# A change to a kernel

A Trainium2 kernel in raw Bass. Each change is traced through the code before it is run; then its result is given, and at the end why.

## The inputs

From the reference program:

~~~python
kernel_name = 'mk_decoder_preln_d2_seqx_r4_066f32'
~~~

The reference program's inputs, by name, type and shape:

~~~text
x: float32 [2, 512, 256]
ctx_1024: float32 [2, 1024, 256]
mask_Bx1x1xS2_if1: int32 [2, 1, 1, 1024]
L0_attn_norm_w: float32 [256]
L0_attn_r_w1: float32 [32, 256]
L0_attn_r_b1: float32 [32]
L0_attn_r_w2: float32 [3, 32]
L0_attn_r_b2: float32 [3]
L0_attn_in_proj_w: float32 [1160, 256]
L0_attn_conv_w: float32 [640, 4]
L0_attn_conv_b: float32 [640]
L0_attn_dt_bias: float32 [8]
L0_attn_A_log: float32 [8]
L0_attn_D_param: float32 [8]
L0_attn_gnorm_w: float32 [512]
L0_attn_out_proj_w: float32 [256, 512]
L0_xattn_wq: float32 [256, 256]
L0_xattn_bq: float32 [256]
L0_xattn_wk: float32 [256, 256]
L0_xattn_bk: float32 [256]
L0_xattn_wv: float32 [256, 256]
L0_xattn_bv: float32 [256]
L0_xattn_wo: float32 [256, 256]
L0_xattn_bo: float32 [256]
L0_ffn_w_router: float32 [256, 8]
L0_ffn_b_router: float32 [8]
L0_ffn_w1: float32 [8, 256, 512]
L0_ffn_b1: float32 [8, 512]
L0_ffn_w2: float32 [8, 512, 256]
L0_ffn_b2: float32 [8, 256]
L1_attn_proj_q: float32 [8, 256, 128]
L1_attn_proj_k: float32 [256, 128]
L1_attn_proj_v: float32 [256, 128]
L1_attn_proj_o: float32 [8, 256, 128]
L1_xattn_Wq: float32 [256, 256]
L1_xattn_Wkv: float32 [32, 256]
L1_xattn_Wc: float32 [256, 256]
L1_ffn_Wr: float32 [8, 256]
L1_ffn_W1: float32 [8, 256, 1024]
L1_ffn_b1: float32 [8, 1024]
L1_ffn_Wo: float32 [1024, 256]
L1_ffn_bo: float32 [256]
L1_ffn_gamma: float32 [256]
L1_ffn_beta: float32 [256]
~~~

## The kernel

This version passes the check below. Parts that the changes do not touch are left out, as marked.

~~~python
from contextlib import ExitStack
import concourse.bass as bass
from concourse import mybir
ALU = mybir.AluOpType
ACT = mybir.ActivationFunctionType
AX = mybir.AxisListType
F32 = mybir.dt.float32
BF16 = mybir.dt.bfloat16
I32 = mybir.dt.int32
U32 = mybir.dt.uint32
P = 128
B, S, D = 2, 512, 256
T = B * S
# ... lines 14 to 16 left out
KD = D // P
BANK = 512
# ... lines 19 to 40 left out
def inverse_deviations_gpsimd(pool, mhalf, mv, rstd, eps, var_ready, eps_added, rstd_ready):
    for b in range(B):
        tiles = slice(b * TB, (b + 1) * TB)
        pool.wait_ge(var_ready, b + 1)
        pool.tensor_scalar(rstd[:, tiles], mv[:, tiles, 1], eps, None, ALU.add).then_inc(eps_added, 1)
# ... lines 46 to 72 left out
class ExpertWeights:
    EXP = 8
# ... lines 75 to 77 left out
        self.F = 512 if self.first else 1024
# ... lines 79 to 85 left out
    def load_expert(self, eng, e):
        def cut(name):
            return self.A[self.pre + name][bass.ds(e, 1), :, :, :].rearrange("e p k f -> p (e k) f")
        F = self.F
        eng.dma_start(self.W1[:, :, bass.ds(e * F, F)], cut("w1")).then_inc(self.loaded, 16)
# ... lines 91 to 109 left out
def mamba_stage(nc, ctx, sh, A):
    HEADS, HD, DI, DS, TAPS = 8, 64, 512, 64, 4
# ... lines 112 to 115 left out
    PS, X, XN, XT, ident = sh.PS, sh.X, sh.XN, sh.XT, sh.ident
    stage = ExitStack()
    mhalf = sh.mhalf
    def sb(name, shape, dt=F32):
        return stage.enter_context(nc.sbuf_tensor("m_" + name, shape, dt))
    def sem(name):
        return ctx.enter_context(nc.semaphore("m_" + name))
# ... lines 123 to 142 left out
    dtr, ab, sp, dt = (sb(n, [HEADS, T]) for n in ("dtr", "ab", "sp", "dt"))
# ... lines 144 to 148 left out
    XH = area.take([P, MX, T])
    BC = sb("BC", [DS, 2, T])
# ... lines 151 to 154 left out
    E = [sb(f"E{n}", [P, 5 * BANK]) for n in range(2)]
# ... lines 156 to 164 left out
    proj_done, proj_taken = sem("proj_done"), sem("proj_taken")
# ... lines 166 to 187 left out
    with stage, nc.Block() as block:
        @block.sync
        def _(sp_):
            for dst, name in ((nw, "m_nw"), (rw1, "m_rw1"), (rw2, "m_rw2"), (rb1, "m_rb1"),
# ... lines 192 to 195 left out
                sp_.dma_start(dst[tuple(slice(None) for _ in dst.shape)], src).then_inc(small_in, 16)
# ... lines 197 to 200 left out
        def _(pool):
# ... lines 202 to 222 left out
            pool.tensor_tensor(base[:, :, :], base[:, :, :], XN[:, :, :], ALU.add).then_inc(base_ready, 1)
# ... lines 224 to 227 left out
            for n in range(B * MX):
# ... lines 229 to 231 left out
                pool.tensor_tensor(YG[:, m, cols], yt[n % 2], SZ[:, m, cols], ALU.mult).then_inc(yg_ready, 1)
# ... lines 233 to 236 left out
        def _(dve):
            c = Chain(dve, own_v)
            layernorm_vector(dve, c.link, X, XL, st6, mv, rstd, var_ready, rstd_ready, normed)
            for b in range(B):
                tiles = slice(b * TB, (b + 1) * TB)
                dve.wait_ge(squared, (b + 1) * TB)
                dve.tensor_scalar(rr[:, tiles], ms[:, tiles], 1.0 / D, RMS_EPS, ALU.mult, ALU.add).then_inc(ms_ready, 1)
            dve.wait_ge(small_in, 16 * NSMALL)
            for i in range(NT):
                dve.wait_ge(rms_ready, i // TB + 1)
                dve.scalar_tensor_tensor(out=XN[:, i, :], in0=XL[:, i, :], scalar=rms[:, i:i + 1],
                                         in1=nw[:, :], op0=ALU.mult, op1=ALU.mult).then_inc(xn_ready, 1)
# ... lines 249 to 265 left out
            dve.tensor_tensor(lg[:, :, :], lg[:, :, :], mxl[:, :].unsqueeze(2).to_broadcast([P, B, 3]),
                              ALU.subtract).then_inc(lg_ready, 1)
            for n, (what, _, rows, m) in enumerate(convs):
                w = cwbc[:, m, :] if what == "bc" else cwx[:, m, :]
                xc, cv = XC[n % 2], CV[n % 2]
                dve.wait_ge(proj_taken, 2 * (n + 2))
# ... lines 272 to 281 left out
                if n == 1:
# ... lines 283 to 287 left out
                    dve.tensor_scalar(TD[:, 1, :, :], PS[:, 2, NT * HEADS:2 * NT * HEADS].rearrange("p (i h) -> p i h", i=NT),
                                      -1.0, None, ALU.mult).then_inc(td_ready, 1)
# ... lines 290 to 294 left out
            dve.tensor_tensor(pmam[:, :], pr[:, :, 1], pr[:, :, 2], ALU.add).then_inc(pr_ready, 1)
            for n in range(B * TB):
# ... lines 297 to 299 left out
                dve.tensor_tensor(GT[:, b, o:o + P], GT[:, b, o:o + P], tri[:, :], ALU.mult).then_inc(g_ready, 1)
            for i in range(NT):
                dve.wait_ge(xh_mm, i + 1)
                dve.tensor_tensor(XD[:, i, :].rearrange("p (h c) -> p h c", h=HEADS),
                                  PS[:, 6 + i % 2, :].rearrange("p (h c) -> p h c", h=HEADS),
                                  TD[:, 0, i, :].unsqueeze(2).to_broadcast([P, HEADS, HD]),
                                  ALU.mult).then_inc(xd_ready, 1)
# ... lines 307 to 323 left out
            def gate(n):
# ... lines 325 to 330 left out
                dve.scalar_tensor_tensor(out=yt[n // 2 % 2], in0=XH[:, m, cols], scalar=Dv[:, m:m + 1],
                                         in1=PS[:, 2 + (n // 2) % 2, :], op0=ALU.mult, op1=ALU.add).then_inc(yt_ready, 1)
            def mean_squares(b):
                tiles = slice(b * TB, (b + 1) * TB)
                dve.wait_ge(ss_mm, b + 1)
                dve.tensor_scalar(gr[:, tiles], PS[:, 7, tiles], 1.0 / DI, GN_EPS, ALU.mult, ALU.add).then_inc(ms_ready, 1)
            def take_output(b):
# ... lines 338 to 341 left out
                for i in range(b * TB, (b + 1) * TB):
                    dve.wait_ge(out_mm, i + 1)
                    dve.scalar_tensor_tensor(out=X[:, i, :], in0=PS[:, out_bank(i), 0:D], scalar=gr[:, i:i + 1],
                                             in1=base[:, i, :], op0=ALU.mult, op1=ALU.add).then_inc(out_taken, 1)
# ... lines 346 to 358 left out
        def silu_of(act, n):
            if n >= len(convs):
                return
            what, _, rows, m = convs[n]
            bias = cbbc[:, m:m + 1] if what == "bc" else cbx[:, m:m + 1]
            dst = BC if what == "bc" else XH
            act.wait_ge(conv_ready, n + 1)
            act.activation(dst[:, m, :], CV[n % 2][0:rows, :, :], ACT.Silu, bias=bias).then_inc(silu_ready, 1)
        @block.scalar
        def _(act):
# ... lines 369 to 379 left out
            for n, (what, _, rows, m) in enumerate(mtiles):
                for b in range(B):
                    j = 2 * n + b
                    act.wait_ge(proj_done, j + 1)
                    src = PS[0:rows, 4 + j % 4, :]
                    if what == "dt":
                        dst = dtr[:, b * S:(b + 1) * S]
                        act.activation(dst, src, ACT.Identity, bias=hp[:, 0:1]).then_inc(proj_taken, 1)
                    elif what == "z":
                        act.activation(SZ[:, m, b * S:(b + 1) * S], src, ACT.Silu).then_inc(proj_taken, 1)
                    else:
# ... lines 391 to 395 left out
                        act.activation(XC[k % 2][0:rows, b, PAD:PAD + S], src, ACT.Copy).then_inc(proj_taken, 1)
                if what == "dt":
                    act.wait_ge(proj_taken, 2)
# ... lines 399 to 443 left out
        def _(pe):
# ... lines 445 to 447 left out
            for n, (what, col, rows, m) in enumerate(mtiles):
                for b in range(B):
                    j = 2 * n + b
                    pe.wait_ge(xT_ready, KD * B)
                    if j >= 4:
                        pe.wait_ge(proj_taken, j - 3)
# ... lines 454 to 456 left out
                    last.then_inc(proj_done, 1)
# ... lines 458 to 478 left out
            pe.wait_ge(proj_taken, 2 * len(mtiles))
# ... lines 480 to 529 left out
            for n in range(B * HEADS):
                b, h = divmod(n, HEADS)
                half = slice((h % 2) * HD, (h % 2 + 1) * HD)
# ... lines 533 to 557 left out
HEADS, HD = 16, 16
GH = 4
NG = HEADS // GH
UNITS = B * NG
VW = 32
# ... lines 563 to 569 left out
TAIL_ROWS = 3
# ... lines 571 to 573 left out
class Attention:
    LOADS = 7
    def __init__(self, nc, ctx, stage, PS, name, NK, KH, ident, identb):
        def sb(n, shape, dt=F32):
            return stage.enter_context(nc.sbuf_tensor(name + n, shape, dt))
        def sem(n):
            return ctx.enter_context(nc.semaphore(name + n))
        self.PS, self.ident, self.identb = PS, ident, identb
        self.NK, self.KT, self.C, self.KH = NK, NK // P, TB * NK // BANK, KH
# ... lines 583 to 605 left out
    def sync(self, sp, load, between, also=None):
# ... lines 607 to 616 left out
    def tensor(self, pe, between=None, meanwhile=None):
        PS, KT, C = self.PS, self.KT, self.C
        def scores(u, buf, rnd, c, j, first=False):
            qt, half = divmod(c, C // TB)
            if c == 0 and j == 0:
                pe.wait_ge(self.loaded[buf], (rnd + 1) * (16 * self.LOADS))
            if not (first and c == 0 and j < 2):
                pe.wait_ge(self.max_done, u * (GH * C) + (GH * c + j - 1))
            pe.matmul(PS[:, j % 2, :], self.Qs[buf][:, j, qt * P:(qt + 1) * P],
                      self.Ks[buf][:, j % self.KH, half * BANK:(half + 1) * BANK],
                      start=True, stop=True).then_inc(self.s_done, 1)
        def transposed_scores(u, buf, kt, p, first):
            if kt == 0 and p == 0:
                pe.wait_ge(self.q_ready, u * 2 + 2)
            if not (first and kt == 0):
                pe.wait_ge(self.exp_done, u * (2 * KT) + (2 * kt + p - 1))
            for j in (2 * p, 2 * p + 1):
                last = pe.matmul(PS[:, 2 + j, :], self.Ks[buf][:, j % self.KH, kt * P:(kt + 1) * P],
                                 self.Qs[buf][:, j, :], start=True, stop=True)
            last.then_inc(self.st_done, 1)
        def values(u, buf, kt, p, first=False):
            pe.wait_ge(self.exp_done, u * (2 * KT) + (2 * kt + p + 1))
            if kt == 0 and p == 0 and not first:
                pe.wait_ge(self.o_copied, u)
            for j in (2 * p, 2 * p + 1):
                last = pe.matmul(PS[32 * j:32 * j + 32, 6, :], self.Vs[buf][:, kt, j % self.KH, :],
                                 self.E[kt % 2][:, j, :], start=(kt == 0), stop=(kt == KT - 1),
# ... lines 644 to 657 left out
        def step(u, buf, nxt, first=False, last=False):
# ... lines 659 to 665 left out
            for kt in range(KT):
                for p in range(2):
                    if not last and kt > 0:
                        scores(u + 1, (buf + 1) % 3, nxt, kt, 2 * p)
                    transposed_scores(u, buf, kt, p, first)
                    if not last:
                        scores(u + 1, (buf + 1) % 3, nxt, kt, 2 + p if kt == 0 else 2 * p + 1)
                    if kt > 0:
                        values(u, buf, kt - 1, p, first)
                if kt == 1 and not first:
                    output_transposes(u - 1)
                if last:
                    meanwhile(pe, kt, KT)
        for c in range(C):
            for j in range(GH):
# ... lines 681 to 688 left out
    def vector(self, dve, between=None, meanwhile=None):
        PS, C = self.PS, self.C
        def maxima(u, c, heads=range(GH)):
            qt, half = divmod(c, C // TB)
            for j in heads:
                dve.wait_ge(self.s_done, u * (GH * C) + (GH * c + j + 1))
                dve.tensor_reduce(self.mx[:, qt, j, half:half + 1], PS[:, j % 2, :], AX.X,
                                  ALU.max).then_inc(self.max_done, 1)
        def negated(u, first=False):
            dve.wait_ge(self.max_done, (u + 1) * (GH * C))
# ... lines 699 to 706 left out
            dve.tensor_scalar(self.MT[:, :, :, 0], self.m[:, :, :], -1.0, None, ALU.mult).then_inc(self.m_final, 1)
            dve.wait_ge(self.m_final, u * 2 + 2)
            dve.scalar_tensor_tensor(out=self.MT[:, :, :, 1], in0=self.m[:, :, :], scalar=-1.0,
                                     in1=self.MT[:, :, :, 0], op0=ALU.mult,
                                     op1=ALU.subtract).then_inc(self.m_ready, 1)
        def tails(u, buf):
            dve.wait_ge(self.mT_done, u + 1)
            for j in (2, 3):
                last = dve.tensor_copy(self.Qs[buf][TAIL:ROWS, j, :],
                                       PS[32 * j:32 * j + TAIL_ROWS, 7, :].bitcast(BF16)[:, 0:S])
            last.then_inc(self.q_ready, 1)
        def normalise(u):
            src = PS[:, 7, :].rearrange("p (t j c) -> p t j c", t=TB, j=GH)
            dve.wait_ge(self.oT_done, u + 1)
            dve.reciprocal(self.rc[:, :, :], src[:, :, :, HD]).then_inc(self.own, 1)
            dve.wait_ge(self.own, u + 1)
            for qt in range(TB):
                last = dve.tensor_tensor(
                    self.Otok[:, bass.ds(u, 1), qt, :]
                    .rearrange("p u (j c) -> p (u j) c", j=GH),
                    src[:, qt, :, 0:HD], self.rc[:, qt, :].unsqueeze(2).to_broadcast([P, GH, HD]), ALU.mult)
# ... lines 728 to 753 left out
    def scalar(self, act):
        PS, KT = self.PS, self.KT
        def tails(u, buf):
            act.wait_ge(self.mT_done, u + 1)
            for j in (0, 1):
                last = act.activation(self.Qs[buf][TAIL:ROWS, j, :],
                                      PS[32 * j:32 * j + TAIL_ROWS, 7, :].bitcast(BF16)[:, 0:S], ACT.Copy)
            last.then_inc(self.q_ready, 1)
        def copy_output(u, last=False):
# ... lines 763 to 768 left out
        def step(u, buf, nxt, first=False, last=False):
            tails(u, buf)
            for kt in range(KT):
                for p in range(2):
                    act.wait_ge(self.st_done, u * (2 * KT) + (2 * kt + p + 1))
                    if not (first and kt < 2):
                        act.wait_ge(self.av_done, u * (2 * KT) + (2 * kt + p - 3))
                    act.activation(self.E[kt % 2][:, 2 * p:2 * p + 2, :], PS[:, 2 + 2 * p:4 + 2 * p, :],
                                   ACT.Exp, scale=0.25).then_inc(self.exp_done, 1)
                if kt == 0 and not first:
                    copy_output(u - 1)
        self.steps(act, step)
        copy_output(UNITS - 1, last=True)
class Splitter:
    def __init__(self, nc, ctx, space, name, dst, rows, n):
        self.F, self.R = [space[:, i, :] for i in range(2)], [space[:, 2 + i, :] for i in range(2)]
        self.dst, self.rows, self.n = dst, rows, n
        self.f_ready, self.p0_ready, self.r_ready, self.p1_ready, self.p2_ready = (
            ctx.enter_context(nc.semaphore(f"{name}{s}"))
            for s in ("f_ready", "p0_ready", "r_ready", "p1_ready", "p2_ready"))
    def buffer(self, dve, n):
        if n >= 2:
            dve.wait_ge(self.r_ready, n - 1)
        return self.F[n % 2][0:self.rows[n]]
    def scalar(self, act, lo, hi):
        for n in range(lo, hi + 1):
            if n < hi:
                act.wait_ge(self.f_ready, n + 1)
                act.activation(self.dst(n, 0), self.F[n % 2][0:self.rows[n]], ACT.Copy).then_inc(self.p0_ready, 1)
            if n > lo:
# ... lines 799 to 811 stand in the diff
def store_query_tails(sp, q_stack, qtail, done):
    sp.dma_start(q_stack[:, Q_DRAM - TAIL_ROWS:, :, :].rearrange("u r h n -> r u (h n)"),
                 qtail[:, :].unsqueeze(1).to_broadcast([TAIL_ROWS, UNITS, GH * S])).then_inc(done, 16)
def store_parts(sp, stack, order, parts, b, done):
    groups = NG // KD
    for slot, part in enumerate(order):
        for g in range(groups):
            dst = stack[b * NG:(b + 1) * NG, slot * HD:(slot + 1) * HD, :, :]
            dst = dst.rearrange("(m g) d h n -> g (d h) m n", m=KD)[g]
            src = parts(part)[g * GH * HD:(g + 1) * GH * HD, :, :]
            sp.dma_start(dst, src).then_inc(done, 16)
def load_unit(sp, at, q_stack, k_stack, values):
    def load(u, buf):
        for dst, src, runs in ((at.Ks[buf], k_stack, K_RUNS), (at.Qs[buf], q_stack, Q_RUNS)):
            for r, row in enumerate(runs):
                lo, hi = STACK_RUNS[r], STACK_RUNS[r + 1]
                sp.dma_start(dst[lo:hi, :, :], src[bass.ds(u, 1), row:row + hi - lo, :, :]
                             .rearrange("u r h n -> r (u h) n")).then_inc(at.loaded[buf], 16)
        sp.dma_start(at.Vs[buf][:, :, :, :],
                     values[:, bass.ds(u, 1), :, :, :].rearrange("p u t h c -> p (u t) h c")).then_inc(at.loaded[buf], 16)
    return load
class OutputProjection:
    def __init__(self, at, sh, sem, w, w_in, w_loads):
        self.at, self.sh, self.w, self.w_in, self.w_loads = at, sh, w, w_in, w_loads
        self.o_placed, self.oT_done, self.oT_ready, self.out_mm, self.out_taken = (
            sem("po_" + n) for n in ("o_placed", "oT_done", "oT_ready", "out_mm", "out_taken"))
    @staticmethod
    def bank(i):
# ... lines 840 to 849 left out
    def project(self, pe, tiles):
        for i in tiles:
# ... lines 852 to 855 left out
            for k in range(KD):
                last = pe.matmul(self.sh.PS[:, self.bank(i), 0:D], self.sh.XT[:, k, i * P:(i + 1) * P],
                                 self.w[:, k, :], start=(k == 0), stop=(k == KD - 1))
            last.then_inc(self.out_mm, 1)
    def tensor_meanwhile(self, pe, kt, KT):
        if kt == KT // 4:
            self.transposes(pe, 0)
        for n in range(2):
            if kt == KT // 2 + n:
# ... lines 865 to 868 left out
    def vector(self, dve, b):
        sh = self.sh
        dve.wait_ge(self.at.o_normed, (b + 1) * NG)
        dve.tensor_copy(sh.XN[:, b * TB:(b + 1) * TB, :].rearrange("p t (g c) -> p g t c", g=NG),
                        self.at.Otok[:, b * NG:(b + 1) * NG, :, :]).then_inc(self.o_placed, 1)
        for k in range(KD):
            dve.wait_ge(self.oT_done, b * KD + k + 1)
            dve.tensor_copy(sh.XT[:, k, b * S:(b + 1) * S], sh.PS[:, k, :]).then_inc(self.oT_ready, 1)
        for i in range(b * TB, (b + 1) * TB):
            dve.wait_ge(self.out_mm, i + 1)
            dve.tensor_tensor(sh.X[:, i, :], sh.X[:, i, :], sh.PS[:, self.bank(i), 0:D],
                              ALU.add).then_inc(self.out_taken, 1)
class Norm:
    def __init__(self, nc, ctx, stage, sh, name, eps=1e-05):
        def sb(n, shape):
            return stage.enter_context(nc.sbuf_tensor(name + n, shape, F32))
        self.sh, self.eps = sh, eps
        self.st6, self.mv, self.rstd = sb("st6", [P, NT, 6]), sb("mv", [P, NT, 2]), sb("rstd", [P, NT])
        self.own, self.var_ready, self.eps_added, self.rstd_ready, self.xn_ready, self.xT_done, self.xT_ready = (
            ctx.enter_context(nc.semaphore(name + n))
# ... lines 889 to 898 left out
    def scalar(self, act):
        for g in range(KD * B):
            b, k = divmod(g, KD)
            act.wait_ge(self.xT_done, g + 1)
            act.activation(self.sh.XT[:, k, b * S:(b + 1) * S], self.sh.PS[:, g, :], ACT.Copy).then_inc(self.xT_ready, 1)
def cross_stage(nc, ctx, sh, A):
    NK = 1024
    PS, X, XN, XT = sh.PS, sh.X, sh.XN, sh.XT
    stage = ExitStack()
    def sb(name, shape, dt=F32):
        return stage.enter_context(nc.sbuf_tensor("c_" + name, shape, dt))
    def sem(name):
        return ctx.enter_context(nc.semaphore("c_" + name))
# ... lines 912 to 914 left out
    VB = sb("VB", [P, UNITS, NK // P, GH, VW])
    at = Attention(nc, ctx, stage, PS, "c_a", NK, GH, sh.ident, sh.identb)
    ctxT = area.take([P, KD, B * NK])
    wq, wk, wv = (area.take([P, KD, D]) for _ in range(3))
    bq, bk = area.take([P, KD]), area.take([P, KD])
    bv = area.take([P, D])
    maski = at.E[0][:, :, :].rearrange("p j s -> p (j s)").bitcast(I32).rearrange("p (b n) -> p b n", b=B)
    ind = area.take([P, B, NK])
    ktc = area.take([TAIL_ROWS, 2])
    otok = at.Otok[0:TAIL_ROWS, :, :, :].rearrange("r u t c -> r (u t c)").bitcast(BF16)
    ktail = otok[:, 0:B * NK].rearrange("r (b n) -> r b n", b=B)
    KP = [area.take([P, B, KD, NK], BF16) for _ in range(3)]
    QP = [area.take([P, KD, T], BF16) for _ in range(3)]
    q_stack = nc.dram_tensor("c_q_stack", [UNITS, Q_DRAM, GH, S], BF16, kind="Internal").ap()
    k_stack = nc.dram_tensor("c_k_stack", [UNITS, K_DRAM, GH, NK], BF16, kind="Internal").ap()
    small_in, wv_in, wo_in, mask_in = (sem(n) for n in ("small_in", "wv_in", "wo_in", "mask_in"))
    ctx_in = [sem(f"ctx_in{b}") for b in range(B)]
    NSMALL = 6
    proj_done, proj_taken = sem("proj_done"), sem("proj_taken")
    ind_ready, tail_ready, tail_stored = sem("ind_ready"), sem("tail_ready"), sem("tail_stored")
    k_stored = [sem(f"k_stored{b}") for b in range(B)]
    q_stored = [sem(f"q_stored{b}") for b in range(B)]
    v_ones, xb_ready, qtail_set = sem("v_ones"), sem("xb_ready"), sem("qtail_set")
    NKC = B * KD * 2
    NV = B * NK // P
    NQC = B * KD
# ... lines 941 to 946 stand in the diff
            return KP[part][:, b, m, half * BANK:(half + 1) * BANK]
        b, m = divmod(n, KD)
        return QP[part][:, m, b * S:(b + 1) * S]
    sp_l = Splitter(nc, ctx, at.E[1][:, :, :], "c_s", dst, [P] * (NKC + NQC), NKC + NQC)
    projection = OutputProjection(at, sh, sem, wo, wo_in, 2)
    with stage, nc.Block() as block:
        @block.sync
        def _(sp):
            for d, name in ((wq, "c_wq"), (bq, "c_bq"), (wk, "c_wk"), (bk, "c_bk"), (ktc, "c_ktc"), (bv, "c_bv")):
                sp.dma_start(d[tuple(slice(None) for _ in d.shape)], A[name]).then_inc(small_in, 16)
            sp.dma_start(maski, A["mask"].unsqueeze(0).to_broadcast([P, B, NK])).then_inc(mask_in, 16)
            for b in range(B):
                sp.dma_start(ctxT[:, :, b * NK:(b + 1) * NK], A["ctxT"][:, :, b * NK:(b + 1) * NK]).then_inc(ctx_in[b], 16)
            sp.dma_start(wv[:, :, :], A["c_wv"]).then_inc(wv_in, 16)
            sp.dma_start(wo[:, :, :], A["c_wo"]).then_inc(wo_in, 16)
            sp.dma_start(bo[:, :], A["c_bo"]).then_inc(wo_in, 16)
            sp.wait_ge(qtail_set, 2)
            store_query_tails(sp, q_stack, at.qtail, tail_stored)
            sp.wait_ge(tail_ready, B)
            for b in range(B):
                for h in range(GH):
                    sp.dma_start(k_stack[b * NG:(b + 1) * NG, K_DRAM - TAIL_ROWS:, h, :].rearrange("u r n -> r u n"),
                                 ktail[:, b, :].unsqueeze(1).to_broadcast([TAIL_ROWS, NG, NK])).then_inc(tail_stored, 16)
            for b in range(B):
                sp.wait_ge(sp_l.p2_ready, (b + 1) * KD)
                store_parts(sp, q_stack, Q_ROWS, lambda part: QP[part][:, :, b * S:(b + 1) * S], b, q_stored[b])
            def store_k(b):
                sp.wait_ge(sp_l.p2_ready, NQC + (b + 1) * NKC // B)
# ... lines 975 to 987 stand in the diff
                weights.load_expert(sp, e)
        @block.gpsimd
        def _(pool):
            pool.memset(at.qtail[:, :], 0.0).then_inc(qtail_set, 1)
            nm.gpsimd(pool)
            pool.wait_ge(qtail_set, 1)
            pool.tensor_scalar(at.qtail[:, :], at.qtail[:, :], sh.query_tail[:, 0:1], None,
                               ALU.add).then_inc(qtail_set, 1)
            pool.wait_ge(qtail_set, 2)
            for g in range(UNITS):
                last = pool.memset(VB[:, g, :, :, HD:VW], 1.0)
            last.then_inc(v_ones, 1)
            sp_l.gpsimd(pool, 0, NKC + NQC)
            pool.wait_ge(wo_in, 32)
            pool.wait_ge(nm.xn_ready, B)
            for i in range(NT):
                last = pool.tensor_tensor(X[:, i, :], X[:, i, :], bo[:, :], ALU.add)
            last.then_inc(xb_ready, 1)
        @block.vector
# ... lines 1007 to 1039 stand in the diff
        @block.scalar
        def _(act):
            nm.scalar(act)
            sp_l.scalar(act, 0, NQC + NKC)
            act.wait_ge(sp_l.p2_ready, NQC + NKC)
            at.scalar(act)
        @block.tensor
# ... lines 1047 to 1083 stand in the diff
            projection.tensor(pe)
def shared_kv_stage(nc, ctx, sh, A):
    H, DK = 8, 128
    UN = B * H
    G = UN * TB
    LAG = 3
    STEPS = G + 2 * TB + LAG + 1
    def output_part(g):
        v, m = divmod(g - LAG, TB)
        return v - 1, m
    def projection_part(g):
        v, i = divmod(g - LAG - 1, TB)
        return v - 2, i
    PS, X, XN, XT = sh.PS, sh.X, sh.XN, sh.XT
    stage = ExitStack()
    def sb(name, shape, dt=F32):
        return stage.enter_context(nc.sbuf_tensor("s_" + name, shape, dt))
    def sem(name):
        return ctx.enter_context(nc.semaphore("s_" + name))
    nm = Norm(nc, ctx, stage, sh, "s_n")
    wq, wo = sb("wq", [P, H, KD, DK]), sb("wo", [P, H, D])
    wk, wv = sb("wk", [P, KD, DK]), sb("wv", [P, KD, DK])
    KTr, V = sb("KT", [P, T]), sb("V", [P, NT, DK])
    QT = [sb(f"QT{n}", [P, S]) for n in range(2)]
    NPB = LAG + 2
    Pr = [sb(f"Pr{n}", [P, S]) for n in range(NPB)]
# ... lines 1110 to 1119 left out
    with stage, nc.Block() as block:
        @block.sync
        def _(sp):
            sp.dma_start(wk[:, :, :], A["s_wk"]).then_inc(wkv_in, 16)
            sp.dma_start(wv[:, :, :], A["s_wv"]).then_inc(wkv_in, 16)
            sp.dma_start(wq[:, :, :, :], A["s_wq"]).then_inc(wq_in, 16)
# ... lines 1126 to 1129 left out
        def _(pool):
            nm.gpsimd(pool)
            for g in range(G):
# ... lines 1133 to 1135 left out
                pool.tensor_scalar(Pn[g % NPB][:, :], Pr[g % NPB][:, :], rs[:, g % NPB:g % NPB + 1], None,
                                   ALU.mult).then_inc(pn_ready, 1)
        @block.vector
        def _(dve):
# ... lines 1140 to 1146 left out
            def maximum(g):
# ... lines 1148 to 1152 left out
                dve.tensor_scalar(nmx[:, g % NPB:g % NPB + 1], mx[:, g % NPB:g % NPB + 1], -1.0, None,
                                  ALU.mult).then_inc(nmx_ready, 1)
# ... lines 1155 to 1159 left out
            def take_transposes(g):
                n, qt = divmod(g, TB)
# ... lines 1162 to 1166 left out
            def take_output(b):
                for bank in range(2):
                    dve.wait_ge(y_mm, (b + 1) * H)
                    i = b * TB + 2 * bank
                    dve.tensor_tensor(X[:, i:i + 2, :], X[:, i:i + 2, :],
                                      PS[:, 6 + bank, :].rearrange("p (i d) -> p i d", i=2),
                                      ALU.add).then_inc(y_taken, 1)
# ... lines 1174 to 1184 left out
        def _(act):
# ... lines 1186 to 1200 left out
            for g in range(STEPS):
                n, qt = divmod(g, TB)
# ... lines 1203 to 1214 left out
        def _(pe):
# ... lines 1216 to 1218 left out
            for b in range(B):
                for k in range(KD):
                    last = pe.matmul(PS[:, 4 + b, :], wk[:, k, :], XT[:, k, b * S:(b + 1) * S],
                                     start=(k == 0), stop=(k == KD - 1))
                last.then_inc(kv_mm, 1)
            for i in range(0, NT, 2):
# ... lines 1225 to 1227 left out
                for j in range(2):
                    for k in range(KD):
                        last = pe.matmul(PS[:, 4 + n % 4, j * DK:(j + 1) * DK], XT[:, k, (i + j) * P:(i + j + 1) * P],
                                         wv[:, k, :], start=(k == 0), stop=(k == KD - 1))
# ... lines 1232 to 1236 left out
            def query_part(n, k):
                b, h = divmod(n, H)
                if n >= 1 and k == 0:
                    pe.wait_ge(q_ready, n)
                last = pe.matmul(PS[:, 4, :], wq[:, h, k, :], XT[:, k, b * S:(b + 1) * S],
# ... lines 1242 to 1244 left out
            def scores(g):
                n, qt = divmod(g, TB)
# ... lines 1247 to 1269 left out
            def project(n, i):
                b, h = divmod(n, H)
# ... lines 1272 to 1282 left out
            for g in range(STEPS):
                n, qt = divmod(g, TB)
# ... lines 1285 to 1296 left out
class Context:
    def __init__(self, nc, ctx, A):
        def sb(n, shape):
            return ctx.enter_context(nc.sbuf_tensor("ctx_" + n, shape, F32))
        NK = A["h_ctxT"].shape[2]
        self.NKT = NK // P
        self.ctxT = sb("T", [P, KD, NK])
        self.w = sb("w", [P, KD, 2 * HD])
        self.kv = sb("kv", [P, self.NKT, 2 * HD])
        self.rows = nc.dram_tensor("ctx_rows", [NK, 2 * HD], F32, kind="Internal").ap()
        self.loaded, self.mm, self.ready, self.stored = (
            ctx.enter_context(nc.semaphore("ctx_" + n)) for n in ("loaded", "mm", "ready", "stored"))
        self.A = A
    def load(self, sp):
        sp.dma_start(self.w[:, :, :], self.A["h_wkv"]).then_inc(self.loaded, 16)
        sp.dma_start(self.ctxT[:, :, :], self.A["h_ctxT"]).then_inc(self.loaded, 16)
    def tensor(self, pe, bank):
        pe.wait_ge(self.loaded, 32)
        for t in range(self.NKT):
            for k in range(KD):
                last = pe.matmul(bank[:, t * 2 * HD:(t + 1) * 2 * HD], self.ctxT[:, k, t * P:(t + 1) * P],
                                 self.w[:, k, :], start=(k == 0), stop=(k == KD - 1), skip_group_check=True)
        last.then_inc(self.mm, 1)
    def vector(self, dve, bank):
        dve.wait_ge(self.mm, 1)
        dve.tensor_copy(self.kv[:, :, :], bank.rearrange("p (t c) -> p t c", t=self.NKT)).then_inc(self.ready, 1)
    def store(self, sp):
        sp.wait_ge(self.ready, 1)
        sp.dma_start(self.rows.rearrange("(t p) c -> p t c", p=P), self.kv[:, :, :]).then_inc(self.stored, 16)
def hard_cross_stage(nc, ctx, sh, A):
    NK = 1024
    PS, X, XN, XT = sh.PS, sh.X, sh.XN, sh.XT
    stage = ExitStack()
    def sb(name, shape, dt=F32):
        return stage.enter_context(nc.sbuf_tensor("h_" + name, shape, dt))
    def sem(name):
        return ctx.enter_context(nc.semaphore("h_" + name))
    nm = Norm(nc, ctx, stage, sh, "h_n")
    wc = sb("wc", [P, KD, D])
    VB = sb("VB", [P, UNITS, TB, 1, VW])
    at = Attention(nc, ctx, stage, PS, "h_a", S, 1, sh.ident, sh.identb)
    ctxT = sh.context.ctxT
    wq = sb("wq", [P, KD, D])
    QF = sb("QF", [P, KD, T])
    QP = [sb(f"QP{n}", [P, KD, T], BF16) for n in range(3)]
    KP = [sb(f"KP{n}", [HD, B, S], BF16) for n in range(3)]
    ktail = sb("ktail", [TAIL_ROWS, S], BF16)
    ktc = sb("ktc", [TAIL_ROWS, 1])
# ... lines 1345 to 1347 left out
    GM = sb("GM", [P, NT, 2 * HD])
    q_stack = nc.dram_tensor("h_q_stack", [UNITS, Q_DRAM, GH, S], BF16, kind="Internal").ap()
# ... lines 1350 to 1353 left out
    kT_mm, v_ones, v_ready, qtail_set = (sem(n) for n in ("kT_mm", "v_ones", "v_ready", "qtail_set"))
    tail_zero, tail_ready, tail_stored = (sem(n) for n in ("tail_zero", "tail_ready", "tail_stored"))
# ... lines 1356 to 1358 left out
    NQC = B * KD
    def dst(n, part):
        if n < NQC:
            b, m = divmod(n, KD)
            return QP[part][:, m, b * S:(b + 1) * S]
        return KP[part][:, n - NQC, :]
    LATER = 2
    spl = Splitter(nc, ctx, at.E[1][:, :, :], "h_s", dst, [P] * NQC + [HD] * B, NQC + B)
    projection = OutputProjection(at, sh, sem, wc, wc_in, 1)
    with stage, nc.Block() as block:
        @block.sync
        def _(sp):
            sp.dma_start(ktc[:, :], A["h_ktc"]).then_inc(small_in, 16)
            sp.dma_start(wq[:, :, :], A["h_wq"]).then_inc(w_in, 16)
# ... lines 1373 to 1375 left out
            def spread(rows, src):
                return rows[:, :, 0, :].rearrange("u r n -> r u n"), src.unsqueeze(1).to_broadcast([src.shape[0], rows.shape[0], S])
            sp.wait_ge(tail_ready, 1)
            d, src = spread(k_stack[:, K_DRAM - TAIL_ROWS:, :, :], ktail[:, :])
            sp.dma_start(d, src).then_inc(tail_stored, 16)
            for b in range(B):
                sp.wait_ge(spl.p2_ready, (b + 1) * KD)
                store_parts(sp, q_stack, Q_ROWS, lambda part: QP[part][:, :, b * S:(b + 1) * S], b, q_stored[b])
            def store_k(b):
                sp.wait_ge(spl.p2_ready, NQC + b + 1)
                for slot, part in enumerate(K_ROWS):
                    d, src = spread(k_stack[b * NG:(b + 1) * NG, slot * HD:(slot + 1) * HD, :, :], KP[part][:, b, :])
                    sp.dma_start(d, src).then_inc(k_stored[b], 16)
            def rest():
                store_k(1)
                sp.wait_ge(k_stored[1], 16 * len(K_ROWS))
                sp.wait_ge(q_stored[1], 16 * Q_STORES)
                sp.wait_ge(v_ready, B)
# ... lines 1394 to 1398 left out
            at.sync(sp, load_unit(sp, at, q_stack, k_stack, VB), rest)
        @block.gpsimd
        def _(pool):
            nm.gpsimd(pool)
            pool.memset(VB[:, :, :, :, :], 1.0).then_inc(v_ones, 1)
            pool.memset(at.qtail[:, :], 0.0).then_inc(qtail_set, 1)
            pool.wait_ge(qtail_set, 1)
            pool.wait_ge(v_ones, 1)
            pool.tensor_scalar(at.qtail[:, :], at.qtail[:, :], sh.query_tail[:, 0:1], None,
                               ALU.add).then_inc(qtail_set, 1)
            pool.memset(ktail[:, :], 0.0).then_inc(tail_zero, 1)
            pool.wait_ge(small_in, 16)
            pool.wait_ge(tail_zero, 1)
            pool.wait_ge(qtail_set, 2)
            pool.tensor_scalar(ktail[:, :], ktail[:, :], ktc[:, 0:1], None, ALU.add).then_inc(tail_ready, 1)
            pool.wait_ge(tail_ready, 1)
            spl.gpsimd(pool, 0, NQC)
            pool.wait_ge(sh.context.stored, 16)
            def find(b):
                for i in range(b * TB, (b + 1) * TB):
                    pool.wait_ge(row_ready, i + 1)
                    pool.indirect_dma_start(out=GM[:, i, :], out_offset=None, in_=sh.context.rows,
                                            in_offset=bass.IndirectOffsetOnAxis(ap=row[:, i:i + 1], axis=0),
                                            ).then_inc(found[b], 16)
            find(0)
            spl.gpsimd(pool, NQC, NQC + 1)
            find(1)
            spl.gpsimd(pool, NQC + 1, NQC + 2)
        @block.vector
        def _(dve):
            nm.vector(dve)
# ... lines 1430 to 1435 stand in the diff
                dve.wait_ge(sc_mm, i + 1)
                dve.max(top[:, i, :], PS[:, bank:bank + 2, :]).then_inc(top_ready, 1)
                dve.wait_ge(top_ready, i + 1)
                dve.max_index(idx[:, i, :], top[:, i, :],
                              PS[:, bank:bank + 2, :].rearrange("p h n -> p (h n)")).then_inc(idx_ready, 1)
                dve.wait_ge(idx_ready, i + 1)
                dve.tensor_scalar(row[:, i:i + 1], idx[:, i, 0:1], float(b * NK), None, ALU.add).then_inc(row_ready, 1)
            def take_found(b):
                dve.wait_ge(kT_mm, b + 1)
                dve.tensor_copy(spl.buffer(dve, NQC + b), PS[0:HD, 7, :]).then_inc(spl.f_ready, 1)
# ... lines 1446 to 1451 stand in the diff
            take_found(0)
            for i in range(TB + LATER, NT):
                best(i)
            at.vector(dve, between=lambda: take_found(1), meanwhile=lambda: projection.vector(dve, 0))
            projection.vector(dve, 1)
        @block.scalar
        def _(act):
            nm.scalar(act)
            for n in range(NQC):
                b, m = divmod(n, KD)
                act.wait_ge(spl.f_ready, n + 1)
                act.activation(QF[:, m, b * S:(b + 1) * S], spl.F[n % 2], ACT.Copy).then_inc(qf_ready, 1)
                spl.scalar(act, n, n + 1)
            spl.scalar(act, NQC, NQC + 1)
            spl.scalar(act, NQC + 1, NQC + 2)
            act.wait_ge(spl.p2_ready, NQC + B)
            at.scalar(act)
        @block.tensor
        def _(pe):
            nm.tensor(pe)
            pe.wait_ge(w_in, 16)
            pe.wait_ge(nm.xT_ready, KD * B)
            for n in range(NQC):
                b, m = divmod(n, KD)
                for k in range(KD):
                    last = pe.matmul(PS[:, 4 + n, :], wq[:, k, m * P:(m + 1) * P], XT[:, k, b * S:(b + 1) * S],
                                     start=(k == 0), stop=(k == KD - 1))
                last.then_inc(qf_mm, 1)
            def context_scores(i):
# ... lines 1481 to 1484 left out
                for half in range(2):
                    for k in range(KD):
                        c0 = b * NK + half * BANK
                        last = pe.matmul(PS[:, 2 * (i % 2) + half, :], QF[:, k, i * P:(i + 1) * P],
                                         ctxT[:, k, c0:c0 + BANK], start=(k == 0), stop=(k == KD - 1))
                last.then_inc(sc_mm, 1)
            def found_keys(b):
                pe.wait_ge(found[b], 16 * TB)
                pe.wait_ge(spl.f_ready, NQC + b)
                for i in range(TB):
                    last = pe.transpose(PS[0:HD, 7, i * P:(i + 1) * P], GM[:, b * TB + i, 0:HD], sh.ident[:, :])
# ... lines 1496 to 1502 left out
            def between():
                found_keys(1)
                pe.wait_ge(spl.f_ready, NQC + B)
            at.tensor(pe, between=between, meanwhile=projection.tensor_meanwhile)
            projection.tensor(pe)
def experts_stage(nc, ctx, sh, A, layer):
    first = layer == 0
    weights = sh.weights[layer]
    EXP, F, KF, pre = weights.EXP, weights.F, weights.KF, weights.pre
    NB1 = F // BANK
    PS, X, XN, XT = sh.PS, sh.X, sh.XN, sh.XT
    stage = ExitStack()
    def sb(name, shape, dt=F32):
        return stage.enter_context(nc.sbuf_tensor(pre + name, shape, dt))
    def sem(name):
        return ctx.enter_context(nc.semaphore(pre + name))
# ... lines 1519 to 1522 left out
    B1 = sb("B1", [P, EXP * F])
# ... lines 1524 to 1532 left out
    before = sb("before", [P, NT + 1, EXP])
# ... lines 1534 to 1542 left out
    Hs = [sb(f"H{n}", [P, F]) for n in range(2)]
# ... lines 1544 to 1571 left out
    def rows(t):
        return bass.ds(t * P, P)
    with stage, nc.Block() as block:
        @block.sync
        def _(sp):
# ... lines 1577 to 1580 left out
            sp.dma_start(B1[:, :], A[pre + "b1"].to_broadcast([P, EXP * F])).then_inc(b_in, 16)
# ... lines 1582 to 1587 left out
            def load(t, p):
                if not known_below(t, 2):
                    sp.wait_ge(xsT_mm, t - 1)
                sp.dma_start(Xs[p][:, :], xs[rows(t), :]).then_inc(xs_in[p], 16)
            def step(t, p):
# ... lines 1593 to 1595 left out
                sp.dma_start(ys[rows(t), :], Ys[p][:, :]).then_inc(stored[p], 16)
# ... lines 1597 to 1610 left out
        def _(pool):
# ... lines 1612 to 1619 left out
            if not first:
# ... lines 1621 to 1623 left out
                for i in range(NT):
                    last = pool.tensor_tensor(XN[:, i, :], XN[:, i, :], B2[:, :], ALU.add)
# ... lines 1626 to 1640 left out
        def _(dve):
# ... lines 1642 to 1659 left out
            if first:
                dve.tensor_tensor(lg[:, :, :], lg[:, :, :], top[:, :, 0:1].to_broadcast([P, NT, EXP]),
                                  ALU.subtract).then_inc(lg_ready, 1)
# ... lines 1663 to 1694 left out
            def hidden(t, p):
# ... lines 1696 to 1700 left out
                dve.tensor_tensor(Hs[p][:, :], PS[:, b0:b0 + NB1, :].rearrange("p h n -> p (h n)"),
                                  B1[:, bass.ds(e * F, F)], ALU.add).then_inc(h_sum, 1)
# ... lines 1703 to 1719 left out
            if first:
                for i in range(NT):
                    dve.wait_ge(gathered[i // TB], 16 * TB)
                    dve.scalar_tensor_tensor(out=X[:, i, :], in0=YG[:, i, :], scalar=prob[:, i:i + 1],
                                             in1=X[:, i, :], op0=ALU.mult, op1=ALU.add).then_inc(xb_ready, 1)
# ... lines 1725 to 1787 left out
        def _(pe):
# ... lines 1789 to 1825 left out
            def transpose_h(t, p):
# ... lines 1827 to 1832 left out
                for k in range(KF):
                    bank = 5 + p if first else 5 + k // TB
# ... lines 1835 to 1865 left out
def layouts(np, I):
# ... lines 1867 to 1872 left out
    def rows(v):
# ... lines 1874 to 1952 left out
def decoder(nc, A, out, stages=None):
    ctx = ExitStack()
    with ctx:
        sh = Shared()
        sh.PS = ctx.enter_context(nc.psum_tensor("PS", [P, 8, BANK], F32))
        sh.X = ctx.enter_context(nc.sbuf_tensor("X", [P, NT, D], F32))
        sh.XN = ctx.enter_context(nc.sbuf_tensor("XN", [P, NT, D], F32))
        sh.XT = ctx.enter_context(nc.sbuf_tensor("XT", [P, KD, T], F32))
        sh.mhalf = ctx.enter_context(nc.sbuf_tensor("mhalf", [P, NT], F32))
        sh.zero = ctx.enter_context(nc.sbuf_tensor("zero", [P, D], F32))
        sh.ident = ctx.enter_context(nc.sbuf_tensor("ident", [P, P], F32))
        sh.identb = ctx.enter_context(nc.sbuf_tensor("identb", [P, P], BF16))
        sh.query_tail = ctx.enter_context(nc.sbuf_tensor("query_tail", [TAIL_ROWS, 1], F32))
        sh.area = ctx.enter_context(nc.sbuf_tensor("area", [P, AREA], F32))
# ... lines 1967 to 1989 left out
~~~

## The check

Each version is built for the chip and then run in the instruction-level simulator with its race detector on. The run must end, and the outputs must be finite and agree with the reference within bounds. A version can fail by a data race, a semaphore race, a deadlock, NaN or inf, wrong values, a read of memory that it has not written, or a refusal by the build. The simulator fills memory that was never written with NaN and refuses most reads of bytes that still belong to an earlier tile.

## Change 1, to the kernel above

~~~diff
--- before.py
+++ after.py
@@ -799,13 +799,15 @@
                 act.wait_ge(self.r_ready, n)
                 act.activation(self.dst(n - 1, 1), self.R[(n - 1) % 2][0:self.rows[n - 1]],
                                ACT.Copy).then_inc(self.p1_ready, 1)
+    def rest(self, dve, n):
+        f, r = self.F[n % 2][0:self.rows[n]], self.R[n % 2][0:self.rows[n]]
+        dve.wait_ge(self.p0_ready, n + 1)
+        if n >= 2:
+            dve.wait_ge(self.p2_ready, n - 1)
+        dve.tensor_tensor(r, f, self.dst(n, 0), ALU.subtract).then_inc(self.r_ready, 1)
     def gpsimd(self, pool, lo, hi):
         for n in range(lo, hi):
-            f, r = self.F[n % 2][0:self.rows[n]], self.R[n % 2][0:self.rows[n]]
-            pool.wait_ge(self.p0_ready, n + 1)
-            if n >= 2:
-                pool.wait_ge(self.p2_ready, n - 1)
-            pool.tensor_tensor(r, f, self.dst(n, 0), ALU.subtract).then_inc(self.r_ready, 1)
+            r = self.R[n % 2][0:self.rows[n]]
             pool.wait_ge(self.p1_ready, n + 1)
             pool.tensor_tensor(self.dst(n, 2), r, self.dst(n, 1), ALU.subtract).then_inc(self.p2_ready, 1)
 K_STORES, Q_STORES = 2 * len(K_ROWS), 2 * len(Q_ROWS)
@@ -941,6 +943,10 @@
     def k_chunk(n):
         n -= NQC
         return n // 4, n // 2 % 2, n % 2
+    outputs = [("split", n) for n in range(NQC)]
+    for b in range(B):
+        outputs += [("split", NQC + b * NKC // B + c) for c in range(NKC // B)]
+        outputs += [("v", b * NV // B + t) for t in range(NV // B)]
     def dst(n, part):
         if n >= NQC:
             b, m, half = k_chunk(n)
@@ -975,13 +981,14 @@
                 store_parts(sp, k_stack, K_ROWS, lambda part: KP[part][:, b, :, :], b, k_stored[b])
             def rest():
                 store_k(1)
+                sp.wait_ge(proj_taken, NV)
                 sp.wait_ge(k_stored[1], 16 * K_STORES)
                 sp.wait_ge(q_stored[1], 16 * Q_STORES)
             store_k(0)
             sp.wait_ge(tail_stored, 16 * (1 + B * GH))
             sp.wait_ge(k_stored[0], 16 * K_STORES)
             sp.wait_ge(q_stored[0], 16 * Q_STORES)
-            sp.wait_ge(proj_taken, NV)
+            sp.wait_ge(proj_taken, NV // B)
             weights = sh.weights[0]
             at.sync(sp, load_unit(sp, at, q_stack, k_stack, VB), rest, also=lambda u: weights.load_expert(sp, u))
             for e in range(2):
@@ -1007,33 +1014,40 @@
         def _(dve):
             nm.vector(dve)
             dve.wait_ge(small_in, 16 * NSMALL)
-            for n in range(NQC):
-                b, m = divmod(n, KD)
-                dve.wait_ge(proj_done, n + 1)
+            def masks():
+                dve.wait_ge(mask_in, 16)
+                dve.tensor_scalar(ind[:, :, :], maski, 0.0, None, ALU.not_equal).then_inc(ind_ready, 1)
+                dve.wait_ge(ind_ready, 1)
+                for b in range(B):
+                    dve.tensor_scalar(ktail[:, b, :], ind[0:TAIL_ROWS, b, :], ktc[:, 0:1], ktc[:, 1:2], ALU.mult,
+                                      ALU.add).then_inc(tail_ready, 1)
+            for j, (what, n) in enumerate(outputs):
+                dve.wait_ge(proj_done, j + 1)
+                bank = PS[:, 4 + j % 4, :]
+                if what == "v":
+                    if n == 0:
+                        dve.wait_ge(v_ones, 1)
+                    b, kt = divmod(n, NK // P)
+                    dve.tensor_tensor(VB[:, b * NG:(b + 1) * NG, kt, :, 0:HD],
+                                      bank[:, 0:D].rearrange("p (g h c) -> p g h c", g=NG, h=GH),
+                                      bv[:, :].rearrange("p (g h c) -> p g h c", g=NG, h=GH),
+                                      ALU.add).then_inc(proj_taken, 1)
+                    continue
                 f = sp_l.buffer(dve, n)
-                dve.tensor_scalar(f, PS[:, 4 + n % 4, :], bq[:, m:m + 1], None, ALU.add).then_inc(sp_l.f_ready, 1)
-            dve.wait_ge(mask_in, 16)
-            dve.tensor_scalar(ind[:, :, :], maski, 0.0, None, ALU.not_equal).then_inc(ind_ready, 1)
-            dve.wait_ge(ind_ready, 1)
-            for b in range(B):
-                dve.tensor_scalar(ktail[:, b, :], ind[0:TAIL_ROWS, b, :], ktc[:, 0:1], ktc[:, 1:2], ALU.mult,
-                                  ALU.add).then_inc(tail_ready, 1)
-            for n in range(NQC, NQC + NKC):
-                b, m, half = k_chunk(n)
-                dve.wait_ge(proj_done, n + 1)
-                f = sp_l.buffer(dve, n)
-                dve.scalar_tensor_tensor(out=f, in0=PS[:, 4 + n % 4, :], scalar=bk[:, m:m + 1],
-                                         in1=ind[:, b, half * BANK:(half + 1) * BANK], op0=ALU.add,
-                                         op1=ALU.mult).then_inc(sp_l.f_ready, 1)
-            dve.wait_ge(v_ones, 1)
-            for t in range(NV):
-                n = NQC + NKC + t
-                b, kt = divmod(t, NK // P)
-                dve.wait_ge(proj_done, n + 1)
-                dve.tensor_tensor(VB[:, b * NG:(b + 1) * NG, kt, :, 0:HD],
-                                  PS[:, 4 + n % 4, 0:D].rearrange("p (g h c) -> p g h c", g=NG, h=GH),
-                                  bv[:, :].rearrange("p (g h c) -> p g h c", g=NG, h=GH),
-                                  ALU.add).then_inc(proj_taken, 1)
+                if n < NQC:
+                    m = n % KD
+                    dve.tensor_scalar(f, bank, bq[:, m:m + 1], None, ALU.add).then_inc(sp_l.f_ready, 1)
+                else:
+                    if n == NQC:
+                        masks()
+                    b, m, half = k_chunk(n)
+                    dve.scalar_tensor_tensor(out=f, in0=bank, scalar=bk[:, m:m + 1],
+                                             in1=ind[:, b, half * BANK:(half + 1) * BANK], op0=ALU.add,
+                                             op1=ALU.mult).then_inc(sp_l.f_ready, 1)
+                if j > 0 and outputs[j - 1][0] == "split":
+                    sp_l.rest(dve, n - 1)
+                if outputs[j + 1][0] == "v":
+                    sp_l.rest(dve, n)
             dve.wait_ge(xb_ready, 1)
             at.vector(dve, meanwhile=lambda: projection.vector(dve, 0))
             projection.vector(dve, 1)
@@ -1047,37 +1061,30 @@
         def _(pe):
             nm.tensor(pe)
             pe.wait_ge(small_in, 16 * NSMALL)
-            NF = NQC + NKC
-            def bank_free(j):
-                if 4 <= j < NF + 4:
-                    pe.wait_ge(sp_l.f_ready, j - 3)
-                elif j >= NF + 4:
-                    pe.wait_ge(proj_taken, j - 3 - NF)
-            for n in range(NQC):
-                b, m = divmod(n, KD)
-                if m == 0:
+            for j, (what, n) in enumerate(outputs):
+                bank = PS[:, 4 + j % 4, :]
+                if j >= 4:
+                    before, o = outputs[j - 4]
+                    pe.wait_ge(proj_taken if before == "v" else sp_l.f_ready, o + 1)
+                if what == "v":
+                    if n == 0:
+                        pe.wait_ge(wv_in, 16)
+                    for k in range(KD):
+                        last = pe.matmul(bank[:, 0:D], ctxT[:, k, n * P:(n + 1) * P], wv[:, k, :],
+                                         start=(k == 0), stop=(k == KD - 1))
+                elif n < NQC:
+                    b, m = divmod(n, KD)
                     pe.wait_ge(nm.xT_ready, KD * (b + 1))
-                bank_free(n)
-                for k in range(KD):
-                    last = pe.matmul(PS[:, 4 + n % 4, :], wq[:, k, m * P:(m + 1) * P], XT[:, k, b * S:(b + 1) * S],
-                                     start=(k == 0), stop=(k == KD - 1))
-                last.then_inc(proj_done, 1)
-            for n in range(NQC, NF):
-                b, m, half = k_chunk(n)
-                pe.wait_ge(ctx_in[b], 16)
-                bank_free(n)
-                for k in range(KD):
+                    for k in range(KD):
+                        last = pe.matmul(bank, wq[:, k, m * P:(m + 1) * P], XT[:, k, b * S:(b + 1) * S],
+                                         start=(k == 0), stop=(k == KD - 1))
+                else:
+                    b, m, half = k_chunk(n)
+                    pe.wait_ge(ctx_in[b], 16)
                     c0 = b * NK + half * BANK
-                    last = pe.matmul(PS[:, 4 + n % 4, :], wk[:, k, m * P:(m + 1) * P], ctxT[:, k, c0:c0 + BANK],
-                                     start=(k == 0), stop=(k == KD - 1))
-                last.then_inc(proj_done, 1)
-            pe.wait_ge(wv_in, 16)
-            for t in range(NV):
-                j = NF + t
-                bank_free(j)
-                for k in range(KD):
-                    last = pe.matmul(PS[:, 4 + j % 4, 0:D], ctxT[:, k, t * P:(t + 1) * P], wv[:, k, :],
-                                     start=(k == 0), stop=(k == KD - 1))
+                    for k in range(KD):
+                        last = pe.matmul(bank, wk[:, k, m * P:(m + 1) * P], ctxT[:, k, c0:c0 + BANK],
+                                         start=(k == 0), stop=(k == KD - 1))
                 last.then_inc(proj_done, 1)
             pe.wait_ge(proj_taken, NV)
             at.tensor(pe, meanwhile=projection.tensor_meanwhile)
@@ -1430,6 +1437,9 @@
             for n in range(NQC):
                 dve.wait_ge(qf_mm, n + 1)
                 dve.tensor_copy(spl.buffer(dve, n), PS[:, 4 + n, :]).then_inc(spl.f_ready, 1)
+                if n > 0:
+                    spl.rest(dve, n - 1)
+            spl.rest(dve, NQC - 1)
             def best(i):
                 b = i // TB
                 bank = 2 * (i % 2)
@@ -1446,6 +1456,7 @@
                 for g in range(NG):
                     last = dve.tensor_copy(VB[:, b * NG + g, :, 0, 0:HD], GM[:, b * TB:(b + 1) * TB, HD:2 * HD])
                 last.then_inc(v_ready, 1)
+                spl.rest(dve, NQC + b)
             for i in range(TB + LATER):
                 best(i)
             dve.wait_ge(v_ones, 1)
~~~

### Trace

1. The hunks in order.
 - `Splitter`: a new `rest(dve, n)` takes over the first subtraction (F, dst part 0 -> R, `r_ready`). `gpsimd` keeps only the second subtraction.
 - `cross_stage`: a new list `outputs`.
 - Sync queue: `proj_taken` is waited at `NV // B` before the loads, and at `NV` inside `rest`.
 - Vector queue: one loop over `outputs`, with `masks`, `buffer`, `rest` and the V additions into `VB`.
 - Tensor queue: one loop over `outputs`, banks 4 to 7, with `f_ready` or `proj_taken` freeing a bank.
 - `hard_cross_stage`: `spl.rest` after each query copy, once after the loop, and once in `take_found`.

2. Constants: B=2, KD=2, NK=1024. Then NQC=4, NKC=8, NV=16. `outputs` has 28 entries: j 0-3 are splits 0-3, j 4-7 splits 4-7, j 8-15 v 0-7, j 16-19 splits 8-11, j 20-27 v 8-15. The lookup `outputs[j + 1]` happens only for a split, since v entries `continue`. The last split is at j=19, so the index never leaves the list.

3. Does every split get exactly one `rest`, in order?
 - j=0: none. j=1: rest(0). j=2: rest(1). j=3: rest(2). j=4: rest(3).
 - j=7: the previous entry is a split, so rest(6); the next is v, so rest(7).
 - j=16: the previous entry is v and the next a split, so none. j=17: rest(8). j=19: rest(10), rest(11).

 All twelve occur once, ascending, which matches the counts that `r_ready` users assume.

4. Can `buffer` block its own queue? It waits `r_ready >= n - 1`, which is met by rest(n-2). At n=2 it needs rest(0), issued at j=1. At n=4 it needs rest(2), issued at j=3. At n=8 it needs rest(6), issued at j=7. At n=9 it needs 8, that is rest(7), also from j=7. The instruction that raises the count always precedes the wait.

5. Can rest(n) wait on something that needs a later Vector instruction? It waits `p0_ready >= n + 1` and `p2_ready >= n - 1`. The scalar queue at trip n does p0(n) after `f_ready >= n + 1`, then p1(n-1) after `r_ready >= n`.
 - For rest(7) at j=7: p0(7) needs f 8, already issued, and p1(5), which needs r 6. p2_ready >= 6 is p2(5), which needs p1(5). Met.
 - p1(7) then comes only at trip 8, after f_ready 9, which lies behind the eight v entries. Those need `wv_in`, `v_ones` and PE outputs.
 - Pool raises `v_ones` before `sp_l.gpsimd`, and sync issues the wv DMA before its waits. Nothing closes a cycle.
 - rest(11): p2_ready >= 10 needs p1(9), scalar trip 10. Met. Final p1(11) needs r 12. Met.

6. Is each access ordered?
 - rest(n) reads F written on the same engine, where the Trainium skill's VectorE page says the DRAIN after every DVE op does not make a same-engine read-after-write safe. `dve.wait_ge(self.p0_ready, n + 1)` closes it: the scalar read of F came after `f_ready`, so the write has completed. The same wait covers dst part 0.
 - R is overwritten after p2(n-2), and pool waited `p1_ready` for n-2 before that, so both readers are finished.
 - Pool no longer waits on p0 or reads F. Its read of R rests on `p1_ready >= n + 1`, whose activation came after `r_ready >= n + 1`.
 - F reuse: r_ready n-1 follows p0_ready n-1, so the scalar reader is finished too.

7. Operands: `tensor_tensor` with fp32 and bf16 SBUF inputs and fp32 output, all starting at partition 0 (`[0:self.rows[n]]`, KP tiles from partition 0). The inputs share a quadrant, so the two-input hang condition does not arise.

8. Tensor loop, bank reuse.
 - j=4 waits f_ready 1. j=8 waits f_ready 5, from split 4 in bank 4. j=12 waits proj_taken 1, from v 0. j=16 waits proj_taken 5, from v 4. j=20 waits f_ready 9. j=27 waits proj_taken 12, from v 11.
 - Bank 4 + j % 4 agrees on both engines, and `proj_done` is j + 1 on both.
 - V tiles n 0-7 read ctxT columns 0-1023, after the `ctx_in[0]` wait at j=4. Tiles 8-15 read columns 1024-2047, after `ctx_in[1]` at j=16.
 - `xT_ready` is waited per split below 4. At the end, `proj_taken` at NV plus the earlier f_ready waits cover every bank read before attention.

9. `masks` runs at n=4, before the first use of `ind`; it waits `mask_in` and `ind_ready`. Its tail writes feed sync's `tail_ready` wait. No cycle: sync waits there with all needed DMAs already issued. `buffer` before it only waits. `maski` lies in E[0] and the splitter in E[1], so they are apart. `v_ones` is waited at v 0, before any VB addition.

10. The early load: sync now passes at `proj_taken >= 8`. Only the Vector queue increments it, in order, so 8 means v 0-7 are done: `VB[:, 0:4, kt, ...]` for all eight kt. Units 0-3 read exactly those groups. v 8-15 write groups 4-7, different bytes. Units from 4 on need `rest`, which now has `sp.wait_ge(proj_taken, NV)`. The body of `Attention.sync` is left out; `rest` already carried the `k_stored[1]` wait for the same units, so its place must precede unit 4.
 Could the early loads overwrite live data? Ks, Qs and Vs are not shown aliasing ctxT, wv or KP. The aliases printed use E[0], E[1] and Otok. E is written by Exp only after the scalar queue's `p2_ready` wait for 12, and Otok is guarded by `tail_stored`. Where the expert weights lie and when `also` first runs is left out, so no finding rests on it.

11. Hard stage, queries. The scalar queue here does p0(n), waits r n+1, then p1(n) before f n+2. Vector: copy 0; copy 1, rest(0); copy 2 (r 1), rest(1); copy 3 (r 2), rest(2) needing p2 1; rest(3) needing p2 2. Pool reaches `spl.gpsimd(pool, 0, NQC)` after waits on memsets and `small_in` only. p2(1) needs p1(1), which needs r 2, already issued. The QF copy of F[0] precedes p0(0) on the scalar queue, and copy 2 waits beyond it.

12. Hard stage, keys. take_found(0): buffer(4) needs r 3; rest(4) needs p0 5 and p2 3. Pool finishes p2(3) before it stands in `find`. take_found(1): buffer(5) needs r 4; rest(5) needs p0 6 and p2 4. take_found(0) needs neither p2(4) nor find(1), and take_found(1) comes after the last `best` call, so pool sitting in find(1) for `row_ready` cannot block the `best` calls. The scalar queue needs f 6, then r 6, then p2 6 before `at.scalar`, all produced by take_found(1) and pool. PE's `between` waits only f_ready 6, raised before rest(5).

13. Weighing: counts, banks and cross-queue order close in both stages, and arithmetic is the same subtraction in fp32. The riskiest new access is the DMA of VB for early units while V additions for batch 1 still run; `b, kt = divmod(n, NK // P)` with the wait at `NV // B` closes it, together with `proj_taken >= NV` in `rest`. The residue is the omitted body of `Attention.sync` and the weights' placement. The forecast is a pass.

Verdict before the run: it passes the check (chance of passing: 86 in 100).

### Result

The version passed the check.

## Why change 1 passed

A near version failed with a data race:

~~~text
RaceCondition: Single-core race (core 0)
READ(c_aE1) without proper synchronization with prior op WRITE(c_aE1) which is DVE instruction #244, but this READ is only synchronized with DVE instructions through #243.
Prior Instruction I-1621 : DVE TensorTensor wait:S[c_sp2_ready]>=6 out=[dt.float32@c_aE1_set+1536:[[2048, 128], [1, 512]]] in=[dt.float32@c_aE1_set+512:[[2048, 128], [1, 512]], dt.bfloat16@area_set+17420:[[34320, 128], [1, 512]]] op=AluOpType.subtract  update:S[c_sr_ready]++1
[cut]
~~~

From that version to this one:

~~~diff
--- before.py
+++ after.py
@@ -1045,7 +1045,7 @@
                                              in1=ind[:, b, half * BANK:(half + 1) * BANK], op0=ALU.add,
                                              op1=ALU.mult).then_inc(sp_l.f_ready, 1)
-                if n > 0:
+                if j > 0 and outputs[j - 1][0] == "split":
                     sp_l.rest(dve, n - 1)
-                if outputs[j + 1][0] == "v" or n == NQC + NKC - 1:
+                if outputs[j + 1][0] == "v":
                     sp_l.rest(dve, n)
             dve.wait_ge(xb_ready, 1)
~~~

The place where this could most easily break is the step from V outputs back to splits. At j=7 the next entry is `v`, so `rest(7)` runs there. At j=16 (n=8) the previous entry is `v`, and `if j > 0 and outputs[j - 1][0] == "split":` keeps `rest(7)` from running again. Each residual is thus computed once, and `r_ready >= n + 1` means exactly that rest(n) is done.

The near version tested `if n > 0:`. At j=16 it issued a second rest(7). The message shows a rest(7), and both calls would print the same operands and wait: `wait:S[c_sp2_ready]>=6` is n - 1 for n=7, the output offset 1536 is R[1], and the input offset 512 is F[1]. The first rest(7) had already raised `r_ready` to 8, so the activation making part 1 of split 7 could read R[1] while the second write ran. Its queue is ordered by `f_ready >= 9` only behind the Vector write of split 8, which fits "only synchronized with DVE instructions through #243". The reader is cut from the message, so this pair is likely, not named.

The near version's `or n == NQC + NKC - 1` added nothing: split 11 at j=19 is already followed by `v`. The deciding rule, one increment per residual before any reader counts it, comes from the code; the message shows the breach.

On a chip. No chip run of this version is shown, and a pass in the simulator leaves that open.

The trace in hindsight. The forecast was right. Step 3 decided it: it goes through the switches of kind and concludes that all twelve `rest` calls occur once each, with none at j=16, and step 6 closes the R reuse. Step 11 is false where it says "after waits on memsets and `small_in` only": Pool also runs `nm.gpsimd(pool)` and waits `qtail_set >= 2` and `tail_ready >= 1`, which `tensor_scalar` instructions raise. Its conclusion stands. Step 12 is false where it says that PE's `between` "waits only f_ready 6": `found_keys(1)` first waits `found[1]` and `f_ready >= NQC + 1`, which is 5. The `found[1]` DMAs come from Pool after p2(4), which needs rest(4) from the earlier `take_found(0)`, so there is still no cycle. Step 1 is loose where it puts `spl.rest` after each query copy: `if n > 0:` leaves out copy 0, as step 11 has it. Step 10 guesses, on the left-out `Attention.sync` body, that `rest` "must precede unit 4", and leaves open the placement of the expert weights; the pass settles both for the simulator only. Step 13 ranked the early VB loads as riskiest, while the near run's fault was the repeated rest(7).

To carry over. When a software-pipelined helper is moved into a loop that interleaves two kinds of work, list every call by index across each switch of kind, and check that it runs exactly once, since a repeat both rewrites its buffer and advances the counting semaphore its readers rely on.
